# A change to a kernel

A Trainium2 kernel in raw Bass. Each change is traced through the code before it is run; then its result is given, and at the end why.

## The inputs

From the reference program:

~~~python
kernel_name = 'mk_adaln_d2_jaxref_r8_6ee58f'
~~~

The reference program's inputs, by name, type and shape:

~~~text
L0_attn_x_bld: float32 [32, 256, 128]
L0_attn_Wq: float32 [128, 16, 64]
L0_attn_Wkv_down: float32 [128, 32]
L0_attn_Wk_up: float32 [32, 16, 64]
L0_attn_Wv_up: float32 [32, 16, 64]
L0_attn_Wout: float32 [16, 64, 128]
L0_ffn_sg_w: float32 [256, 128]
L0_ffn_su_w: float32 [256, 128]
L0_ffn_sd_w: float32 [128, 256]
L0_ffn_router_w: float32 [8, 128]
L0_ffn_routing_bias: float32 [8]
L0_ffn_wg: float32 [8, 256, 128]
L0_ffn_wu: float32 [8, 256, 128]
L0_ffn_wd: float32 [8, 128, 256]
L0_c: float32 [32, 128]
L0_wmod: float32 [128, 768]
L1_attn_W_z: float32 [128, 128]
L1_attn_W_params: float32 [96, 128]
L1_attn_conv_w: float32 [128, 1, 4]
L1_attn_W_dt: float32 [128, 64]
L1_attn_b_dt: float32 [128]
L1_attn_A_log: float32 [128, 16]
L1_attn_D: float32 [128]
L1_attn_W_out: float32 [128, 128]
L1_ffn_W_r: float32 [128, 128]
L1_ffn_W_k: float32 [128, 128]
L1_ffn_W_v: float32 [128, 128]
L1_ffn_mu_r: float32 [128]
L1_ffn_mu_k: float32 [128]
L1_c: float32 [32, 128]
L1_wmod: float32 [128, 768]
~~~

## The kernel

This version passes the check below. Parts that the changes do not touch are left out, as marked.

~~~python
from contextlib import ExitStack
import concourse.bass as bass
from concourse import mybir
P = 128
SEQ = 256
# ... lines 6 to 12 stand in the diff
PAIRS = HEADS // 2
GROUPS = HEADS // 4
NEXP = 8
NALL = NEXP + 1
NST = 16
RDT = 64
TAPS = 4
# ... lines 20 to 26 left out
AX = mybir.AxisListType.X
ds = bass.ds
SH_A, SC_A, GA, SH_B, SC_B, GB = range(6)
class Shared:
    pass
def constants(nc, ctx, S):
    def sb(name, shape, dt=F32):
        return ctx.enter_context(nc.sbuf_tensor(name, shape, dt))
    S.mod = [sb("mod0", [P, 6, NSEQ + PAD]), sb("mod1", [P, 6, NSEQ + PAD])]
    S.meanw = sb("meanw", [P, P])
    S.center = sb("center", [P, P])
    S.ident = sb("ident", [P, P])
    S.identb = sb("identb", [P, P], BF16)
    S.eps = sb("eps", [P, 1])
    S.spare = sb("spare", [P, 8])
def constants_and_modulation(nc, w, S, loads):
    with ExitStack() as loc:
        def lsb(name, shape, dt=F32):
            return loc.enter_context(nc.sbuf_tensor(name, shape, dt))
# ... lines 46 to 51 left out
        sem = lambda n: loc.enter_context(nc.semaphore(n))
        loaded, silu_done, mod_done, filled, gate_step = map(
            sem, ["loaded", "silu_done", "mod_done", "filled", "gate_step"])
        S.spent_from = loaded.num
        with nc.Block() as block:
            @block.sync
            def _(sp):
                for l in range(2):
                    sp.dma_start(cT[l][:], w[f"c{l}"]).then_inc(loaded, 16)
                    sp.dma_start(wmod[l][:], w[f"wmod{l}"]).then_inc(loaded, 16)
                for sem_loaded, dst, src in loads:
                    sp.dma_start(dst, src).then_inc(sem_loaded, 16)
            @block.scalar
            def _(act):
                act.wait_ge(loaded, 64)
                for l in range(2):
                    nc.scalar.activation(sc[l][:], cT[l][:], ACT.Silu).then_inc(silu_done, 1)
# ... lines 69 to 77 left out
            def _(pool):
# ... lines 79 to 85 left out
                nc.gpsimd.affine_select(out=S.ident[:], in_=S.ident[:], compare_op=ALU.not_equal, fill=1.0,
                                        base=0, pattern=[[-1, P]], channel_multiplier=1).then_inc(filled, 1)
# ... lines 88 to 115 left out
    sb = lambda name, shape: ctx.enter_context(nc.sbuf_tensor(name, shape, F32))
    S.wq = sb("wq", [HD, HEADS, P])
    S.wku = sb("wku", [HD, HEADS, LD])
    S.wvu = sb("wvu", [HD, HEADS, LD])
    S.wo = sb("wo", [HD, HEADS, P])
    S.wlat = sb("wlat", [P, 3, LD])
    return ([(S.wq[:], w["wqT"]), (S.wku[:], w["wkuT"]), (S.wvu[:], w["wvuT"]), (S.wo[:], w["wo"])]
            + [(S.wlat[:, r, :], w["wlat"]) for r in range(3)])
def attention(nc, w, S):
    with ExitStack() as ctx:
        def sb(name, shape, dt=F32):
            return ctx.enter_context(nc.sbuf_tensor(name, shape, dt))
# ... lines 128 to 136 left out
        lnv = sb("lnv", [P, SEQ])
        rstd = sb("rstd", [P, SEQ])
        H = sb("H", [P, 2, SEQ])
# ... lines 140 to 152 left out
        psQ, psC, psM, psY = pb("psQ", 1), pb("psC", 1), pb("psM", 1), pb("psY", 1)
        with ExitStack() as pre:
            sem = lambda n: pre.enter_context(nc.semaphore(n))
# ... lines 156 to 204 left out
        S.spent = range(S.spent_from, nm_out.num + 1)
# ... lines 206 to 208 left out
        mod = S.mod[0]
        with nc.Block() as block:
# ... lines 211 to 217 left out
                def var(n):
                    pe.wait_ge(sq_done, n + 1)
                    nc.tensor.matmul(psM[:, 0:SEQ], S.meanw[:], sq[:], start=True, stop=True).then_inc(var_done, 1)
# ... lines 221 to 383 left out
                def square(n):
                    act.wait_ge(xc_done, n + 1)
                    nc.scalar.activation(sq[:], xc[:], ACT.Square).then_inc(sq_done, 1)
                def inv_std(n):
                    act.wait_ge(var_done, n + 1)
                    nc.scalar.activation(lnv[:], psM[:, 0:SEQ], ACT.Ln, bias=S.eps[:, 0:1]).then_inc(lnv_done, 1)
                    act.wait_ge(lnv_done, n + 1)
                    nc.scalar.activation(rstd[:], lnv[:], ACT.Exp, scale=-0.5).then_inc(rstd_done, 1)
# ... lines 392 to 454 left out
            def _(pool):
                def causal(n, p):
                    pool.wait_ge(exp_done, n * PAIRS + (p + 1 + EXP0))
                    near = prob[:, p % 4, :].rearrange("p (b k q) -> p b k q", b=3, k=2)[:, 0:3:2, :, :]
                    nc.gpsimd.affine_select(out=near, in_=near, compare_op=ALU.is_ge, fill=zero, base=0,
                                            pattern=[[0, 2], [0, 2], [1, P]], channel_multiplier=-1
# ... lines 461 to 466 left out
            def _(dve):
# ... lines 468 to 471 left out
                def normalize(n, par):
# ... lines 473 to 477 left out
                def latent_lo(n, par):
                    dve.wait_ge(lat_hi, n + 1)
                    rows = slice(LD, 2 * LD)
# ... lines 481 to 507 left out
                def residual(n):
                    dve.wait_ge(y_done, n + 1)
                    x = S.X[:, ds(n * SEQ, SEQ)]
                    nc.vector.scalar_tensor_tensor(x, psY[:, 0:SEQ], mod[:, GA, ds(n, 1)], x, ALU.mult, ALU.add
                                                   ).then_inc(x_done, 1)
# ... lines 513 to 532 left out
                def step(n, par, left=2):
# ... lines 534 to 562 left out
MT = 512
NT = TOK // MT
SPT = MT // SEQ
UNITS = 2 * NALL
LEAD = 4
SUB = MT // P
def moe_weights(nc, ctx, w, S):
    sb = lambda name, shape: ctx.enter_context(nc.sbuf_tensor(name, shape, F32))
    S.raw = [sb(n, [P, NALL, 2, P]) for n in ("rawG", "rawU")]
    S.WD = sb("WD", [P, NALL, 2, P])
    S.router = sb("router", [P, NEXP])
    S.rbias = sb("rbias", [P, SUB, NEXP])
# ... lines 575 to 580 left out
CAP = TOK + MT
BLOCKS = 2 * TOK // MT + NEXP
EMPTY = NEXP * CAP
ALLROWS = EMPTY + NEXP * MT
WORK = BLOCKS
SLOT, WEIGHT = P, P + 1
ROWW = P + 2
# ... lines 588 to 590 left out
def moe(nc, w, S):
    rows_in = nc.dram_tensor("rows_in", [ALLROWS, ROWW], F32, kind="Internal").ap()
    rows_out = nc.dram_tensor("rows_out", [OUTROWS, P], F32, kind="Internal").ap()
    with ExitStack() as ctx:
        def sb(name, shape, dt=F32):
            return ctx.enter_context(nc.sbuf_tensor(name, shape, dt))
        raw = S.raw + [S.WD]
        I32 = mybir.dt.int32
        W = sb("W_m", [P, NALL, 3, 2, 2, P], F32R)
        base = sb("base_m", [P, NEXP])
        ends = sb("ends_m", [P, NEXP], I32)
        block_e = sb("block_e", [P, WORK + 4], I32)
        block_r = sb("block_r", [P, WORK + 4], I32)
        with ExitStack() as plan:
            plan_sb = lambda name, shape, dt=F32: plan.enter_context(nc.sbuf_tensor(name, shape, dt))
            T = Shared()
            T.upto = plan_sb("upto", [P, NEXP, NEXP])
            T.limit = plan_sb("limit", [P, NEXP, NT])
            T.jj = plan_sb("jj", [P, WORK + 4])
# ... lines 610 to 624 stand in the diff
        def pb(name, n):
            return ctx.enter_context(nc.psum_tensor(name, [P, n, 512], F32))
        bias = S.rbias
        tri = sb("tri", [P, NEXP, NEXP])
        before = sb("before", [P, P], BF16)
# ... lines 630 to 648 stand in the diff
        pr = sb("pr", [P, SUB, NEXP])
        beats = sb("beats", [P, SUB, NEXP, NEXP])
        ties = sb("ties", [P, SUB, NEXP, NEXP])
        rank = sb("rank", [P, SUB, NEXP])
        mask = sb("mask_m", [P, 2, SUB, NEXP], BF16)
        away = sb("away", [P, 2, SUB, NEXP])
        pick = sb("pick", [P, SUB, NEXP])
        psum2 = sb("psum2", [P, SUB])
        wt = sb("wt", [P, 2, SUB, NEXP])
# ... lines 658 to 662 left out
        psX, psM, psT = pb("psX_m", 1), pb("psM_m", 1), pb("psT_m", 2)
        psG, psU, psY = pb("psG_m", 1), pb("psU_m", 1), pb("psY_d", 1)
        psR = pb("psR_m", 1)
        with ExitStack() as pre:
            sem = lambda n: pre.enter_context(nc.semaphore(n))
            high_w, filled = map(sem, ["m_high", "m_filled"])
# ... lines 669 to 675 stand in the diff
                    nc.gpsimd.memset(tri[:], 1.0)
                    nc.gpsimd.memset(T.upto[:], 1.0)
                    nc.gpsimd.memset(before[:], 1.0)
                    nc.gpsimd.memset(every[:], 1.0)
                    for e in range(NEXP):
                        nc.gpsimd.memset(T.off[:, e:e + 1], float(e * CAP))
                    nc.gpsimd.tensor_copy(look[:, 0:P], S.ident[:]).then_inc(filled, 1)
                    pool.wait_ge(filled, 1)
                    nc.gpsimd.tensor_copy(slots[:], number[:])
                    nc.gpsimd.tensor_copy(T.jj[:], T.jint[:])
                    nc.gpsimd.tensor_copy(T.limit[:], T.limint[:])
                    nc.gpsimd.affine_select(out=tri[:], in_=tri[:], compare_op=ALU.is_ge, fill=0.0, base=-1,
                                            pattern=[[1, NEXP], [-1, NEXP]], channel_multiplier=0)
                    nc.gpsimd.affine_select(out=T.upto[:], in_=T.upto[:], compare_op=ALU.is_ge, fill=0.0, base=0,
                                            pattern=[[1, NEXP], [-1, NEXP]], channel_multiplier=0)
                    nc.gpsimd.affine_select(out=before[:], in_=before[:], compare_op=ALU.is_ge, fill=0.0, base=-1,
                                            pattern=[[1, P]], channel_multiplier=-1).then_inc(filled, 1)
                    pool.wait_ge(filled, 2)
                    pool.wait_ge(S.loaded_moe, S.count_moe)
                    nc.gpsimd.tensor_copy(base[:], T.off[:])
                    nc.gpsimd.tensor_copy(look[:, P:], S.router[:])
                @block.scalar
# ... lines 698 to 722 stand in the diff
            @block.tensor
            def _(pe):
                def centered(t, first=False):
                    if not first:
                        pe.wait_ge(xn_done, t)
                    nc.tensor.matmul(psX[:, 0, :], S.center[:], S.X[:, ds(t * MT, MT)], start=True, stop=True
                                     ).then_inc(xc_done, 1)
                def var(t):
                    pe.wait_ge(sq_done, t + 1)
                    nc.tensor.matmul(psM[:, 0, :], S.meanw[:], sq[:], start=True, stop=True).then_inc(var_done, 1)
                def token_rows(t, par, first=False):
                    pe.wait_ge(h_done, t + 1)
# ... lines 735 to 741 left out
                    last.then_inc(tok_done, 1)
                def counts(t, par):
                    pe.wait_ge(route, t * ROUTE + ROUTE)
                    pe.wait_ge(place, t * PLACE + PLACE0)
# ... lines 746 to 756 left out
                def up(t, par, h, first=False):
                    if h == 0:
                        pe.wait_ge(lo_done, t + 1)
                    if not first:
                        pe.wait_ge(t_done, t * 2 + h)
# ... lines 762 to 767 left out
                def down(t, par, first=False):
                    if not first:
                        pe.wait_ge(x_done, t)
                    for h in range(2):
                        pe.wait_ge(tl_done, t * 2 + h + 1)
                        wh, wl = W[:, NEXP, 2, 0, h, :], W[:, NEXP, 2, 1, h, :]
                        nc.tensor.matmul(psY[:, 0, :], wl, th[:, par, h, :], start=(h == 0), stop=False)
# ... lines 775 to 802 stand in the diff
                    act.wait_ge(xc_done, t + 1)
# ... lines 804 to 812 stand in the diff
                        act.wait_ge(sent[at_t], sends * 16 * 2 * SUB)
                    for k in range(2):
                        nc.scalar.copy(HT[:, at_t, k, :, 0:P].rearrange("p (b c) x -> p b c x", b=2),
                                       halves(psT[:, :, 0:2 * (P + NEXP)])[:, :, :, 0:P])
                    nc.scalar.copy(HT[:, at_t, :, :, SLOT], slots[:, ds(t * SUB, SUB), :].rearrange("p s k -> p k s")
                                   ).then_inc(ht_done, 1)
                def exp_logits(t):
                    act.wait_ge(lg_done, t + 1)
                    nc.scalar.activation(elg[:], lg[:], ACT.Exp, scale=-1.0).then_inc(pr_done, 1)
                def high_part(t, par):
                    act.wait_ge(h_done, t + 1)
# ... lines 824 to 872 stand in the diff
                    for s in range(SUB):
                        for k in range(2):
                            nc.gpsimd.indirect_dma_start(
                                rows_in[:, :], bass.IndirectOffsetOnAxis(ap=idx[:, t % 4, k, s:s + 1], axis=0),
                                HT[:, t % 4, k, s, :], None).then_inc(sent[t % 4], 16)
                for i in range(4):
# ... lines 879 to 895 stand in the diff
                    dve.wait_ge(hi_done, t + 1)
# ... lines 897 to 906 stand in the diff
                    for s in range(SPT):
                        x = S.X[:, ds((t * SPT + s) * SEQ, SEQ)]
                        last = nc.vector.scalar_tensor_tensor(x, psY[:, 0, s * SEQ:(s + 1) * SEQ],
                                                              mod[:, GB, ds(t * SPT + s, 1)], x, ALU.mult, ALU.add)
                    last.then_inc(x_done, 1)
                def add_bias(t, first=False):
# ... lines 913 to 915 left out
                    nc.vector.tensor_tensor(lg[:].rearrange("p (b c) e -> p b c e", b=2),
                                            halves(psT[:, :, 0:2 * (P + NEXP)])[:, :, :, P:],
                                            bias[:].rearrange("p (b c) e -> p b c e", b=2), ALU.add).then_inc(lg_done, 1)
                def choose(t, par):
# ... lines 920 to 922 left out
                    nc.vector.tensor_scalar(elg[:], elg[:], 1.0, None, ALU.add).then_inc(route, 1)
# ... lines 924 to 932 left out
                    nc.vector.tensor_tensor(beats[:], beats[:], ties[:], ALU.add).then_inc(route, 1)
# ... lines 934 to 946 left out
                def rows(t, par, at_t):
                    dve.wait_ge(count_done, t + 1)
                    dve.wait_ge(place, t * PLACE + PLACE0)
                    nc.vector.tensor_tensor(at[:], psR[:, 0, 0:SUB * NEXP].rearrange("p (s e) -> p s e", s=SUB),
                                            base[:].unsqueeze(1).broadcast_to(shape4), ALU.add).then_inc(place, 1)
                    dve.wait_ge(place, t * PLACE + PLACE0 + 1)
                    nc.vector.tensor_tensor(base[:], base[:], psR[:, 0, SUB * NEXP:(SUB + 1) * NEXP], ALU.add
                                            ).then_inc(place, 1)
                    nc.vector.tensor_tensor(low[:], at[:], away[:, par, :, :], ALU.add)
                    nc.vector.tensor_tensor(high[:], at[:], away[:, par, :, :], ALU.subtract).then_inc(place, 1)
                    dve.wait_ge(place, t * PLACE + PLACE0 + 3)
                    nc.vector.tensor_reduce(dest[:, 0, :], low[:], AX, ALU.min)
                    nc.vector.tensor_reduce(dest[:, 1, :], high[:], AX, ALU.max).then_inc(place, 1)
                    dve.wait_ge(place, t * PLACE + PLACE0 + 4)
                    dve.wait_ge(ht_done, t + 1)
                    nc.vector.tensor_copy(idx[:, at_t, :, :], dest[:]).then_inc(place, 1)
                    for k in range(2):
                        last = nc.vector.tensor_tensor(hit[:, k, :, :], at[:],
                                                       dest[:, k, :].unsqueeze(2).broadcast_to(shape4), ALU.is_equal)
                    last.then_inc(place, 1)
                    dve.wait_ge(place, t * PLACE + PLACE0 + 6)
                    nc.vector.tensor_tensor(hit[:], hit[:], wt[:, par, :, :].unsqueeze(1).broadcast_to([P, 2, SUB, NEXP]),
                                            ALU.mult).then_inc(place, 1)
# ... lines 970 to 1063 stand in the diff
            return ctx.enter_context(nc.sbuf_tensor(name, shape, dt))
        def pb(name, n):
            return ctx.enter_context(nc.psum_tensor(name, [P, n, 512], F32))
        wgu = sb("wgu", [P, 2, 2, 2, 2, P], F32R)
        wdn = sb("wdn", [P, 2, 2, 2, P], F32R)
        rows = sb("rows_b", [P, 4, SUB, ROWW])
        slot = sb("slot_b", [P, 4, SUB], mybir.dt.int32)
# ... lines 1071 to 1073 left out
        sg = sb("sg_b", [P, 2, MT])
        tt = sb("tt_b", [P, 2, MT])
        th = sb("th_b", [P, 2, 2, MT], F32R)
        tl = sb("tl_b", [P, 2, 2, MT], F32R)
        yc = sb("yc_b", [P, MT])
        yr = sb("yr_b", [P, 2, SUB, P])
        psI, psG, psU, psY, psO = pb("psI", 1), pb("psG", 2), pb("psU", 2), pb("psY_m", 1), pb("psO", 1)
        names = ["in_done", "hi_done", "lo_done", "gu_done", "silu_done", "t_done", "th_done", "tl_done",
                 "down_done", "yc_done", "out_done", "yr_done", "wgu_done", "wdn_done", "slot_done"]
        (in_done, hi_done, lo_done, gu_done, silu_done, t_done, th_done, tl_done,
         down_done, yc_done, out_done, yr_done, wgu_done, wdn_done, slot_done) = [
             ctx.enter_context(nc.semaphore("e_" + n)) for n in names]
        got = [ctx.enter_context(nc.semaphore(f"e_got{i}")) for i in range(4)]
        put = [ctx.enter_context(nc.semaphore(f"e_put{i}")) for i in range(2)]
# ... lines 1088 to 1092 left out
        with nc.Block() as block:
# ... lines 1094 to 1120 left out
            def _(pe):
# ... lines 1122 to 1128 left out
                def up(b, u, h, first=False):
# ... lines 1130 to 1140 left out
                def down(b, u):
# ... lines 1142 to 1223 left out
                def gate_up(b, h, first=False):
                    dve.wait_ge(silu_done, b * 2 + h + 1)
                    if not first:
                        dve.wait_ge(tl_done, b * 2 + h - 1)
                    nc.vector.tensor_tensor(tt[:, h, :], sg[:, h, :], psU[:, h, :], ALU.mult).then_inc(t_done, 1)
                def product_low(b, u, h):
                    dve.wait_ge(th_done, b * 2 + h + 1)
                    nc.vector.tensor_tensor(tl[:, u % 2, h, :], tt[:, h, :], th[:, u % 2, h, :], ALU.subtract
                                            ).then_inc(tl_done, 1)
# ... lines 1233 to 1270 left out
        def sb(name, shape, dt=F32):
            return ctx.enter_context(nc.sbuf_tensor(name, shape, dt))
# ... lines 1273 to 1275 left out
        sum_done, x_done = [ctx.enter_context(nc.semaphore("c_" + n)) for n in ("sum_done", "x_done")]
        took = [ctx.enter_context(nc.semaphore(f"c_took{i}")) for i in range(DEEP)]
        mod = S.mod[0]
        with nc.Block() as block:
            @block.sync
            def _(sp):
                for t in range(NT):
                    if t >= DEEP:
                        sp.wait_ge(sum_done, t - DEEP + 1)
                    sp.dma_start(routed[:, t % DEEP, :, :, :], rows_out[2 * t * MT:2 * (t + 1) * MT, :].rearrange(
                        "(s p k) c -> p s k c", p=P, k=2)).then_inc(took[t % DEEP], 16)
# ... lines 1287 to 1314 left out
    sb = lambda name, shape: ctx.enter_context(nc.sbuf_tensor(name, shape, F32))
    S.wz = sb("wz", [P, P])
    S.wdd = sb("wdd", [P, P])
    S.wc = sb("wc", [P, 8, NST])
    S.wdt = sb("wdt", [P, P])
    S.wout = sb("wout_s", [P, P])
    S.conv = sb("conv", [P, TAPS])
    S.bdt = sb("bdt", [P, 1])
    S.dskip = sb("dskip", [P, 1])
    S.alog = sb("alog", [P, NST])
# ... lines 1325 to 1330 left out
        def sb(name, shape, dt=F32):
            return ctx.enter_context(nc.sbuf_tensor(name, shape, dt))
# ... lines 1333 to 1344 left out
        xn = sb("xn_s", [P, MT])
        sq = sb("sq_s", [P, MT])
        lnv = sb("lnv_s", [P, MT])
        rstd = sb("rstd_s", [P, MT])
        H = sb("H_s", [P, SPT, TAPS - 1 + SEQ])
# ... lines 1350 to 1354 left out
        part = sb("part_s", [P, SPT * ROW])
# ... lines 1356 to 1374 left out
        psX, psM, psC, psY, psD = pb("psX_s", 1), pb("psM_s", 1), pb("psC_s", 2), pb("psY_s", 2), pb("psD_s", 2)
# ... lines 1376 to 1411 left out
                def _(act):
                    act.wait_ge(S.loaded_mamba, S.count_mamba)
                    nc.scalar.activation(ea[:], alog[:], ACT.Exp).then_inc(expd, 1)
# ... lines 1415 to 1417 left out
                    def after(ins):
                        n[0] += 1
                        ins.then_inc(vstep, 1)
                        dve.wait_ge(vstep, n[0])
# ... lines 1422 to 1447 left out
                def _(pe):
                    pe.wait_ge(vstep, 5)
                    nc.tensor.transpose(psM[0:4 * NST, 0, 0:P], cs4[:].rearrange("p r n -> p (r n)"), S.ident[:])
                    nc.tensor.matmul(psX[:, 0, 0:NST], onesq[:], is_small[:], start=True, stop=True).then_inc(made, 1)
# ... lines 1452 to 1464 left out
        mod = S.mod[1]
# ... lines 1466 to 1470 left out
                def centered(t, first=False):
                    if not first:
                        pe.wait_ge(sz_done, t)
                    nc.tensor.matmul(psX[:, 0, :], S.center[:], S.X[:, ds(t * MT, MT)],
                                     start=True, stop=True).then_inc(xc_done, 1)
                def var(t, first=False):
                    pe.wait_ge(sq_done, t + 1)
                    if not first:
                        pe.wait_ge(gd_done, t - 1)
                    nc.tensor.matmul(psM[:, 0, :], S.meanw[:], sq[:], start=True, stop=True).then_inc(var_done, 1)
# ... lines 1481 to 1552 left out
                def square(t):
                    act.wait_ge(xc_done, t + 1)
                    nc.scalar.activation(sq[:], psX[:, 0, :], ACT.Square).then_inc(sq_done, 1)
                def inv_std(t):
                    act.wait_ge(var_done, t + 1)
                    nc.scalar.activation(lnv[:], psM[:, 0, :], ACT.Ln, bias=S.eps[:, 0:1]).then_inc(lnv_done, 1)
                    act.wait_ge(lnv_done, t + 1)
                    nc.scalar.activation(rstd[:], lnv[:], ACT.Exp, scale=-0.5).then_inc(rstd_done, 1)
# ... lines 1561 to 1703 left out
                def normalize(t):
                    dve.wait_ge(rstd_done, t + 1)
                    nc.vector.tensor_tensor(xn[:], psX[:, 0, :], rstd[:], ALU.mult).then_inc(xn_done, 1)
# ... lines 1707 to 1797 left out
    sb = lambda name, shape: ctx.enter_context(nc.sbuf_tensor(name, shape, F32))
    S.wr, S.wk, S.wv = sb("wr_r", [P, P]), sb("wk_r", [P, P]), sb("wv_r", [P, P])
    S.mu = sb("mu", [P, 2])
# ... lines 1801 to 1804 left out
        def sb(name, shape, dt=F32):
            return ctx.enter_context(nc.sbuf_tensor(name, shape, dt))
# ... lines 1807 to 1812 left out
        lnv = sb("lnv_r", [P, MT])
        rstd = sb("rstd_r", [P, MT])
        xn = sb("xn_r", [P, MT])
        H = sb("H_r", [P, SPT, 1 + SEQ])
# ... lines 1817 to 1826 left out
        psX, psM, psR, psK, psV = pb("psX_r", 2), pb("psM_r", 1), pb("psR_r", 2), pb("psK_r", 1), pb("psV_r", 1)
        with nc.Block() as block:
            @block.vector
            def _(dve):
                nc.vector.memset(H[:, :, 0:1], 0.0)
                nc.vector.memset(one[:], 1.0)
                dve.wait_ge(S.loaded_rwkv, S.count_rwkv)
                nc.vector.tensor_scalar(nmu[:], mu[:], -1.0, 1.0, ALU.mult, ALU.add)
# ... lines 1835 to 1841 left out
        mod = S.mod[1]
        with nc.Block() as block:
            @block.sync
            def _(sp):
                with nc.sync.Fori(0, NT) as n:
                    sp.wait_ge(x_done, n + 1)
                    sp.dma_start(S.out[:, ds(n * MT, MT)], S.X[:, ds(n * MT, MT)]).then_inc(stored, 16)
                sp.wait_ge(stored, 16 * NT)
            @block.tensor
            def _(pe):
                def centered(t, par):
                    pe.wait_ge(xn_done, t - 1 + XN0)
                    nc.tensor.matmul(psX[:, par, :], S.center[:], S.X[:, ds(t * MT, MT)],
                                     start=True, stop=True).then_inc(xc_done, 1)
                def var(t):
                    pe.wait_ge(sq_done, t + 1)
                    pe.wait_ge(lnv_done, t + LV0)
                    nc.tensor.matmul(psM[:, 0, :], S.meanw[:], sq[:], start=True, stop=True).then_inc(var_done, 1)
# ... lines 1860 to 1883 left out
                def square(t, par):
                    act.wait_ge(xc_done, t + 1)
                    nc.scalar.activation(sq[:], psX[:, par, :], ACT.Square).then_inc(sq_done, 1)
# ... lines 1887 to 1889 left out
                def inv_std(t):
                    act.wait_ge(lnv_done, t + 1 + LV0)
                    nc.scalar.activation(rstd[:], lnv[:], ACT.Exp, scale=-0.5).then_inc(rstd_done, 1)
# ... lines 1893 to 1950 left out
                def normalize(t, par):
                    dve.wait_ge(rstd_done, t + 1)
                    nc.vector.tensor_tensor(xn[:], psX[:, par, :], rstd[:], ALU.mult).then_inc(xn_done, 1)
# ... lines 1954 to 2001 left out
    S = Shared()
    S.out = out
    sem = lambda name: ctx.enter_context(nc.semaphore(name))
    with ExitStack() as ctx:
        S.X = ctx.enter_context(nc.sbuf_tensor("X", [P, TOK + PAD * SEQ], F32))
        S.loaded_x = [sem("loaded_x0"), sem("loaded_x1")]
        S.loaded_att, S.loaded_moe, S.loaded_mamba, S.loaded_rwkv = map(
            sem, ["loaded_att", "loaded_moe", "loaded_mamba", "loaded_rwkv"])
        moe_loads, mamba_loads, rwkv_loads = (moe_weights(nc, ctx, w, S), mamba_weights(nc, ctx, w, S),
                                              rwkv_weights(nc, ctx, w, S))
        S.count_moe, S.count_mamba, S.count_rwkv = (16 * len(moe_loads), 16 * len(mamba_loads),
                                                    16 * len(rwkv_loads))
# ... lines 2014 to 2033 left out
    down = lambda a: np.ascontiguousarray(np.moveaxis(np.swapaxes(a, -1, -2).reshape(a.shape[:-2] + (2, P, P)), -2, 0))
# ... lines 2035 to 2065 left out
~~~

## The check

Each version is built for the chip and then run in the instruction-level simulator with its race detector on. The run must end, and the outputs must be finite and agree with the reference within bounds. A version can fail by a data race, a semaphore race, a deadlock, NaN or inf, wrong values, a read of memory that it has not written, or a refusal by the build. The simulator fills memory that was never written with NaN and refuses most reads of bytes that still belong to an earlier tile. The race detector takes semaphore waits and drains, with what follows from them, as order. Queue order serves between TensorE's matmuls and transposes, except in the row-tile case below; on another engine it does not order a compute instruction's write after an earlier compute instruction's read, whatever the distance. It also counts as data races, when nothing orders them, two engines on one PSUM bank and 32-partition quadrant, reads included; two matmuls from different row tiles of one tiling mode into one bank and quadrant; and two Pool instructions in which different Q7 cores both read or both write the same 16 partitions, the cores being counted from each operand's start partition. A wait on an engine's compute instruction covers its earlier compute instructions. Most reads of SBUF or PSUM bytes last written under another tensor's name are refused, padding included.

## Change 1, to the kernel above

~~~diff
--- before.py
+++ after.py
@@ -6,7 +6,7 @@
 NSEQ = 32
 TOK = NSEQ * SEQ
 FIRST = 4 * SEQ
-PAD = 8
+PAD = 6
 HEADS = 16
 LD = 32
 HD = 64
@@ -610,15 +610,22 @@
             T.jint = plan_sb("jint", [P, WORK + 4], I32)
             T.limint = plan_sb("limint", [P, NEXP, NT], I32)
             T.off = plan_sb("off_m", [P, NEXP])
-            T.zeros = plan_sb("zeros_b", [P, SUB, P])
-            T.tails = plan_sb("tails", [P, 2 * NEXP, SUB, 2])
+            T.tails = plan_sb("tails", [P, NEXP, SUB, ROWW])
+            T.ends_e = plan_sb("ends_e", [P, NEXP, SUB, 2])
+            T.cnt = plan_sb("cnt_b", [P, NEXP])
+            T.more = plan_sb("more", [P, NEXP, NT])
+            T.nb = plan_sb("nb", [P, NEXP])
+            T.cum3 = plan_sb("cum3", [P, NEXP, NEXP])
+            T.cum = plan_sb("cum", [P, NEXP])
+            T.past = plan_sb("past", [P, WORK + 4, NEXP])
+            T.gone = plan_sb("gone", [P, WORK + 4, NEXP])
+            T.ej, T.skip, T.rj, T.part = [plan_sb(n, [P, WORK + 4]) for n in ("ej", "skip_b", "rj", "part_b")]
             T.spill = plan_sb("spill", [P, 2 * NEXP, SUB], I32)
             T.cleared = plan.enter_context(nc.semaphore("b_cleared"))
-            dispatch(nc, w, S, rows_in, raw, W, base, T)
-            plan_blocks(nc, S, rows_in, base, ends, block_e, block_r, T)
+            dispatch(nc, w, S, rows_in, raw, W, base, ends, block_e, block_r, T)
         expert_blocks(nc, S, rows_in, rows_out, W, block_e, block_r)
     combine(nc, S, rows_out)
-def dispatch(nc, w, S, rows_in, raw, W, base, T):
+def dispatch(nc, w, S, rows_in, raw, W, base, ends, block_e, block_r, T):
     with ExitStack() as ctx:
         def sb(name, shape, dt=F32):
             return ctx.enter_context(nc.sbuf_tensor(name, shape, dt))
@@ -630,19 +637,17 @@
         every = sb("every", [P, P], BF16)
         look = sb("look", [P, P + NEXP])
         sq = sb("sq_m", [P, MT])
-        lnv = sb("lnv_m", [P, MT])
         rstd = sb("rstd_m", [P, MT])
-        xn = sb("xn_m", [P, MT])
         H = sb("H_m", [P, 2, MT])
         Hh = sb("Hh_m", [P, 2, MT], F32R)
         Hl = sb("Hl_m", [P, 2, MT], F32R)
-        sg = sb("sg_m", [P, 2, MT])
-        tt = sb("tt_m", [P, 2, MT])
+        sg = sb("sg_m", [P, MT])
+        tt = sb("tt_m", [P, MT])
         th = sb("th_m", [P, 2, 2, MT], F32R)
         tl = sb("tl_m", [P, 2, 2, MT], F32R)
         HT = sb("HT_m", [P, 4, 2, SUB, ROWW])
-        number = sb("number", [P, (NT + 4) * SUB, 2], mybir.dt.int32)
-        slots = sb("slots", [P, (NT + 4) * SUB, 2])
+        number = sb("number", [P, NT * SUB, 2], mybir.dt.int32)
+        slots = sb("slots", [P, NT * SUB, 2])
         idx = sb("idx_m", [P, 4, 2, SUB], mybir.dt.int32)
         lg = sb("lg", [P, SUB, NEXP])
         elg = sb("elg", [P, SUB, NEXP])
@@ -669,7 +674,8 @@
             with nc.Block() as block:
                 @block.gpsimd
                 def _(pool):
-                    nc.gpsimd.iota(number[:], pattern=[[2 * P, (NT + 4) * SUB], [1, 2]], base=0, channel_multiplier=2)
+                    nc.gpsimd.sem_clear(S.spent)
+                    nc.gpsimd.iota(number[:], pattern=[[2 * P, NT * SUB], [1, 2]], base=0, channel_multiplier=2)
                     nc.gpsimd.iota(T.spill[:], pattern=[[MT, 2 * NEXP], [P, SUB]], base=DUMP, channel_multiplier=1)
                     nc.gpsimd.iota(T.jint[:], pattern=[[1, WORK + 4]], base=0, channel_multiplier=0)
                     nc.gpsimd.iota(T.limint[:], pattern=[[0, NEXP], [MT, NT]], base=0, channel_multiplier=0)
@@ -698,25 +704,32 @@
                 def _(act):
                     act.wait_ge(S.loaded_moe, S.count_moe)
                     for i, t in enumerate(raw):
-                        nc.scalar.copy(W[:, :, i, 0, :, :], t[:]).then_inc(high_w, 1)
+                        nc.scalar.copy(W[:, NEXP, i, 0, :, :], t[:, NEXP, :, :]).then_inc(high_w, 1)
                 @block.vector
                 def _(dve):
                     for i, t in enumerate(raw):
                         dve.wait_ge(high_w, i + 1)
-                        nc.vector.tensor_tensor(W[:, :, i, 1, :, :], t[:], W[:, :, i, 0, :, :], ALU.subtract)
+                        nc.vector.tensor_tensor(W[:, NEXP, i, 1, :, :], t[:, NEXP, :, :], W[:, NEXP, i, 0, :, :],
+                                                ALU.subtract)
         names = ["xc_done", "sq_done", "var_done", "lnv_done", "rstd_done", "xn_done", "h_done", "hi_done", "lo_done",
                  "tok_done", "lg_done", "ht_done", "pr_done", "route", "count_done", "place", "gu_done", "silu_done",
-                 "t_done", "th_done", "tl_done", "down_done", "x_done", "tails_done"]
+                 "t_done", "th_done", "tl_done", "down_done", "x_done", "tails_done", "wh_done", "step", "ends_done"]
         (xc_done, sq_done, var_done, lnv_done, rstd_done, xn_done, h_done, hi_done, lo_done,
          tok_done, lg_done, ht_done, pr_done, route, count_done, place, gu_done, silu_done,
-         t_done, th_done, tl_done, down_done, x_done, tails_done) = [
+         t_done, th_done, tl_done, down_done, x_done, tails_done, wh_done, step, ends_done) = [
              ctx.enter_context(nc.semaphore("m_" + n)) for n in names]
         sent = [ctx.enter_context(nc.semaphore(f"m_sent{i}")) for i in range(4)]
         ROUTE, PLACE, PLACE0 = 11, 9, 1
         mod = S.mod[0]
         shape4 = [P, SUB, NEXP]
         big4 = [P, SUB, NEXP, NEXP]
-        FIRST_H, FIRST_T, FIRST_X = 3, 3, 4
+        LAST = NT - 4
+        def there(t):
+            return not isinstance(t, int) or t < NT
+        def tail(engine, queue, e):
+            end = engine.value_load(ends[0:1, e:e + 1], min_val=e * CAP, max_val=e * CAP + TOK)
+            queue.dma_start(rows_in[ds(end, MT), :].rearrange("(s p) c -> p s c", p=P), T.tails[:, e, :, :]
+                            ).then_inc(T.cleared, 16)
         def halves(t):
             return t.rearrange("p b (c x) -> p b c x", c=2)
         with nc.Block() as block:
@@ -775,28 +788,40 @@
                         nc.tensor.matmul(psY[:, 0, :], wh, th[:, par, h, :], start=False, stop=False)
                         last = nc.tensor.matmul(psY[:, 0, :], wh, tl[:, par, h, :], start=False, stop=(h == 1))
                     last.then_inc(down_done, 1)
-                for t in range(3):
-                    centered(t, first=(t == 0))
-                    var(t)
-                    if t < 2:
-                        token_rows(t, t, first=(t == 0))
-                        for h in range(2):
-                            up(t, t, h, first=(t == 0 and h == 0))
-                    if t == 1:
-                        down(0, 0, first=True)
+                centered(0, first=True)
+                var(0)
+                centered(1)
+                token_rows(0, 0, first=True)
+                var(1)
+                centered(2)
+                token_rows(1, 1)
+                var(2)
+                counts(0, 0)
+                up(0, 0, 0, first=True)
+                up(0, 0, 1)
+                up(1, 1, 0)
+                down(0, 0, first=True)
+                up(1, 1, 1)
                 centered(3)
                 var(3)
-                counts(0, 0)
-                with nc.tensor.Fori(0, NT // 2) as j:
-                    for par in range(2):
-                        n = j * 2 + par
+                def turn(n, par):
+                    if there(n + 2):
+                        token_rows(n + 2, par)
                         up(n + 2, par, 0)
+                    if there(n + 1):
                         down(n + 1, 1 - par)
-                        token_rows(n + 2, par)
+                    if there(n + 2):
                         up(n + 2, par, 1)
+                    if there(n + 1):
+                        counts(n + 1, 1 - par)
+                    if there(n + 4):
                         centered(n + 4)
                         var(n + 4)
-                        counts(n + 1, 1 - par)
+                with nc.tensor.Fori(0, LAST // 2) as j:
+                    for par in range(2):
+                        turn(j * 2 + par, par)
+                for n in range(LAST, NT):
+                    turn(n, n % 2)
             @block.scalar
             def _(act):
                 def square(t):
@@ -804,9 +829,9 @@
                     nc.scalar.activation(sq[:], psX[:, 0, :], ACT.Square).then_inc(sq_done, 1)
                 def inv_std(t):
                     act.wait_ge(var_done, t + 1)
-                    nc.scalar.activation(lnv[:], psM[:, 0, :], ACT.Ln, bias=S.eps[:, 0:1]).then_inc(lnv_done, 1)
+                    nc.scalar.activation(rstd[:], psM[:, 0, :], ACT.Ln, bias=S.eps[:, 0:1]).then_inc(lnv_done, 1)
                     act.wait_ge(lnv_done, t + 1)
-                    nc.scalar.activation(rstd[:], lnv[:], ACT.Exp, scale=-0.5).then_inc(rstd_done, 1)
+                    nc.scalar.activation(rstd[:], rstd[:], ACT.Exp, scale=-0.5).then_inc(rstd_done, 1)
                 def row_copy(t, at_t, sends):
                     act.wait_ge(tok_done, t + 1)
                     if sends is not None:
@@ -824,49 +849,74 @@
                     nc.scalar.copy(Hh[:, par, :], H[:, par, :]).then_inc(hi_done, 1)
                 def silu(t, h):
                     act.wait_ge(gu_done, t * 2 + h + 1)
-                    nc.scalar.activation(sg[:, h, :], psG[:, 0, :], ACT.Silu).then_inc(silu_done, 1)
+                    nc.scalar.activation(sg[:], psG[:, 0, :], ACT.Silu).then_inc(silu_done, 1)
                 def product_high(t, par, h):
                     act.wait_ge(t_done, t * 2 + h + 1)
-                    nc.scalar.copy(th[:, par, h, :], tt[:, h, :]).then_inc(th_done, 1)
-                def shared_half(t, par):
+                    nc.scalar.copy(th[:, par, h, :], tt[:]).then_inc(th_done, 1)
+                def shared_half(t, par, between):
                     for h in range(2):
                         silu(t, h)
+                        if h == 1 and between:
+                            high_part(t + 1, 1 - par)
                         product_high(t, par, h)
                 nc.scalar.preload_act_table_set("natural_log_exp_and_others")
-                for t in range(3):
-                    square(t)
-                    inv_std(t)
-                    high_part(t, t % 2)
-                    if t < 2:
-                        row_copy(t, t, None)
-                        exp_logits(t)
-                        shared_half(t, t)
+                square(0)
+                inv_std(0)
+                square(1)
+                high_part(0, 0)
+                row_copy(0, 0, None)
+                inv_std(1)
+                exp_logits(0)
+                square(2)
+                high_part(1, 1)
+                row_copy(1, 1, None)
+                inv_std(2)
+                exp_logits(1)
+                shared_half(0, 0, False)
+                shared_half(1, 1, True)
+                nc.scalar.preload_act_table_set("natural_log_exp_and_others")
                 square(3)
                 inv_std(3)
-                def turn(t, u, sends):
-                    shared_half(t, u % 2)
-                    high_part(t + 1, (u + 1) % 2)
-                    square(t + 2)
-                    row_copy(t, u, sends)
-                    inv_std(t + 2)
-                    exp_logits(t)
+                def turn(n, u, sends):
+                    if there(n + 2):
+                        row_copy(n + 2, (u + 2) % 4, sends)
+                        shared_half(n + 2, u % 2, there(n + 3))
+                        nc.scalar.preload_act_table_set("natural_log_exp_and_others")
+                    if there(n + 4):
+                        square(n + 4)
+                        inv_std(n + 4)
+                    if there(n + 2):
+                        exp_logits(n + 2)
                 for u in range(4):
-                    turn(u + 2, (u + 2) % 4, 1 if u >= 2 else None)
-                with nc.scalar.Fori(1, NT // 4) as j:
+                    turn(u, u, 1 if u >= 2 else None)
+                with nc.scalar.Fori(1, LAST // 4) as j:
                     for u in range(4):
-                        turn(j * 4 + u + 2, (u + 2) % 4, j + (u + 2) // 4)
+                        turn(j * 4 + u, u, j + (u + 2) // 4)
+                for u in range(4):
+                    turn(LAST + u, u, LAST // 4 + (u + 2) // 4)
+                for i, t in enumerate(raw):
+                    nc.scalar.copy(W[:, 0:NEXP, i, 0, :, :], t[:, 0:NEXP, :, :]).then_inc(wh_done, 1)
+                act.wait_ge(ends_done, 1)
+                for e in range(1, NEXP, 2):
+                    tail(nc.scalar, act, e)
             @block.sync
             def _(sp):
                 sp.wait_ge(tails_done, 1)
                 for n in range(NEXP):
                     here = rows_in[EMPTY + n * MT:EMPTY + (n + 1) * MT, :].rearrange("(s p) c -> p s c", p=P)
-                    sp.dma_start(here[:, :, 0:P], T.zeros[:]).then_inc(T.cleared, 16)
-                    sp.dma_start(here[:, :, P:], T.tails[:, NEXP + n, :, :]).then_inc(T.cleared, 16)
+                    sp.dma_start(here[:, :, 0:P], T.tails[:, n, :, 0:P]).then_inc(T.cleared, 16)
+                    sp.dma_start(here[:, :, P:], T.ends_e[:, n, :, :]).then_inc(T.cleared, 16)
+                sp.wait_ge(ends_done, 1)
+                for e in range(0, NEXP, 2):
+                    tail(nc.sync, sp, e)
+                sp.wait_ge(T.cleared, 16 * 3 * NEXP)
             @block.gpsimd
             def _(pool):
-                nc.gpsimd.memset(T.zeros[:], 0.0)
-                nc.gpsimd.memset(T.tails[:, :, :, 1], 0.0)
-                nc.gpsimd.tensor_copy(T.tails[:, :, :, 0], T.spill[:]).then_inc(tails_done, 1)
+                nc.gpsimd.memset(T.tails[:, :, :, 0:SLOT], 0.0)
+                nc.gpsimd.memset(T.tails[:, :, :, WEIGHT], 0.0)
+                nc.gpsimd.memset(T.ends_e[:, :, :, 1], 0.0)
+                nc.gpsimd.tensor_copy(T.ends_e[:, :, :, 0], T.spill[:, NEXP:, :])
+                nc.gpsimd.tensor_copy(T.tails[:, :, :, SLOT], T.spill[:, 0:NEXP, :]).then_inc(tails_done, 1)
                 for t in range(NT):
                     pool.wait_ge(ht_done, t + 1)
                     pool.wait_ge(place, t * PLACE + PLACE0 + PLACE)
@@ -879,17 +929,16 @@
                     pool.wait_ge(sent[i], 16 * 2 * SUB * NT // 4)
             @block.vector
             def _(dve):
-                def normalize(t, par, first=False, early=False):
+                def normalize(t, par, early=False):
                     dve.wait_ge(rstd_done, t + 1)
-                    if not first:
-                        dve.wait_ge(h_done, t)
-                    nc.vector.tensor_tensor(xn[:], psX[:, 0, :], rstd[:], ALU.mult).then_inc(xn_done, 1)
+                    if not early:
+                        dve.wait_ge(tok_done, t - 1)
+                    h = H[:, par, :]
+                    nc.vector.tensor_tensor(h, psX[:, 0, :], rstd[:], ALU.mult).then_inc(xn_done, 1)
                     dve.wait_ge(xn_done, t + 1)
-                    if not first and not early:
-                        dve.wait_ge(tok_done, t - 1)
                     for s in range(SPT):
-                        cols = slice(s * SEQ, (s + 1) * SEQ)
-                        last = nc.vector.tensor_scalar(H[:, par, cols], xn[:, cols], mod[:, SC_B, ds(t * SPT + s, 1)],
+                        cols = h[:, s * SEQ:(s + 1) * SEQ]
+                        last = nc.vector.tensor_scalar(cols, cols, mod[:, SC_B, ds(t * SPT + s, 1)],
                                                        mod[:, SH_B, ds(t * SPT + s, 1)], ALU.mult, ALU.add)
                     last.then_inc(h_done, 1)
                 def low_part(t, par):
@@ -897,10 +946,10 @@
                     nc.vector.tensor_tensor(Hl[:, par, :], H[:, par, :], Hh[:, par, :], ALU.subtract).then_inc(lo_done, 1)
                 def gate_up(t, h):
                     dve.wait_ge(silu_done, t * 2 + h + 1)
-                    nc.vector.tensor_tensor(tt[:, h, :], sg[:, h, :], psU[:, 0, :], ALU.mult).then_inc(t_done, 1)
+                    nc.vector.tensor_tensor(tt[:], sg[:], psU[:, 0, :], ALU.mult).then_inc(t_done, 1)
                 def product_low(t, par, h):
                     dve.wait_ge(th_done, t * 2 + h + 1)
-                    nc.vector.tensor_tensor(tl[:, par, h, :], tt[:, h, :], th[:, par, h, :], ALU.subtract
+                    nc.vector.tensor_tensor(tl[:, par, h, :], tt[:], th[:, par, h, :], ALU.subtract
                                             ).then_inc(tl_done, 1)
                 def residual(t):
                     dve.wait_ge(down_done, t + 1)
@@ -970,94 +1019,80 @@
                     dve.wait_ge(place, t * PLACE + PLACE0 + 7)
                     nc.vector.tensor_reduce(HT[:, at_t, :, :, WEIGHT], hit[:], AX, ALU.add).then_inc(place, 2)
                 nc.vector.memset(S.spare[:, 0:1], 0.0).then_inc(place, PLACE0)
-                for t in range(3):
-                    normalize(t, t % 2, first=(t == 0), early=(t < 2))
-                    low_part(t, t % 2)
-                    if t < 2:
-                        add_bias(t, first=(t == 0))
-                        if t == 0:
-                            choose(0, 0)
-                        for h in range(2):
-                            gate_up(t, h)
-                            product_low(t, t, h)
+                normalize(0, 0, early=True)
+                low_part(0, 0)
+                add_bias(0, first=True)
+                normalize(1, 1, early=True)
+                choose(0, 0)
+                low_part(1, 1)
+                add_bias(1)
+                gate_up(0, 0)
+                product_low(0, 0, 0)
+                gate_up(0, 1)
+                product_low(0, 0, 1)
+                normalize(2, 0)
+                gate_up(1, 0)
+                product_low(1, 1, 0)
                 residual(0)
-                with nc.vector.Fori(0, NT // 4) as j:
+                gate_up(1, 1)
+                low_part(2, 0)
+                product_low(1, 1, 1)
+                def turn(n, u):
+                    par = u % 2
+                    rows(n, par, u)
+                    if there(n + 1):
+                        choose(n + 1, 1 - par)
+                    if there(n + 2):
+                        gate_up(n + 2, 0)
+                    if there(n + 1):
+                        residual(n + 1)
+                    if there(n + 2):
+                        product_low(n + 2, par, 0)
+                    if there(n + 3):
+                        normalize(n + 3, 1 - par)
+                    if there(n + 2):
+                        gate_up(n + 2, 1)
+                    if there(n + 3):
+                        low_part(n + 3, 1 - par)
+                    if there(n + 2):
+                        product_low(n + 2, par, 1)
+                        add_bias(n + 2)
+                with nc.vector.Fori(0, LAST // 4) as j:
                     for u in range(4):
-                        n, par = j * 4 + u, u % 2
-                        rows(n, par, u)
-                        gate_up(n + 2, 0)
-                        product_low(n + 2, par, 0)
-                        residual(n + 1)
-                        gate_up(n + 2, 1)
-                        normalize(n + 3, 1 - par)
-                        choose(n + 1, 1 - par)
-                        product_low(n + 2, par, 1)
-                        low_part(n + 3, 1 - par)
-                        add_bias(n + 2)
-def plan_blocks(nc, S, rows_in, base, ends, block_e, block_r, T):
-    with ExitStack() as ctx:
-        def sb(name, shape, dt=F32):
-            return ctx.enter_context(nc.sbuf_tensor(name, shape, dt))
-        sem = lambda n: ctx.enter_context(nc.semaphore(n))
-        step, ends_done = map(sem, ["b_step", "b_ends"])
-        cnt = sb("cnt_b", [P, NEXP])
-        more = sb("more", [P, NEXP, NT])
-        nb = sb("nb", [P, NEXP])
-        cum3 = sb("cum3", [P, NEXP, NEXP])
-        cum = sb("cum", [P, NEXP])
-        COUNT = WORK + 4
-        past = sb("past", [P, COUNT, NEXP])
-        gone = sb("gone", [P, COUNT, NEXP])
-        ej = sb("ej", [P, COUNT])
-        skip = sb("skip_b", [P, COUNT])
-        rj = sb("rj", [P, COUNT])
-        part = sb("part_b", [P, COUNT])
-        with nc.Block() as block:
-            @block.gpsimd
-            def _(pool):
-                nc.gpsimd.sem_clear(S.spent)
-            @block.vector
-            def _(dve):
-                n = [0]
+                        turn(j * 4 + u, u)
+                for u in range(4):
+                    turn(LAST + u, u)
+                done = [0]
                 def after(ins):
-                    n[0] += 1
+                    done[0] += 1
                     ins.then_inc(step, 1)
-                    dve.wait_ge(step, n[0])
+                    dve.wait_ge(step, done[0])
+                dve.wait_ge(place, NT * PLACE + PLACE0)
                 nc.vector.tensor_copy(ends[:], base[:]).then_inc(ends_done, 1)
-                after(nc.vector.tensor_tensor(cnt[:], base[:], T.off[:], ALU.subtract))
-                after(nc.vector.tensor_tensor(more[:], cnt[:].unsqueeze(2).broadcast_to([P, NEXP, NT]), T.limit[:], ALU.is_gt))
-                after(nc.vector.tensor_reduce(nb[:], more[:], AX, ALU.add))
-                after(nc.vector.tensor_tensor(cum3[:], T.upto[:], nb[:].unsqueeze(1).broadcast_to([P, NEXP, NEXP]), ALU.mult))
-                after(nc.vector.tensor_reduce(cum[:], cum3[:], AX, ALU.add))
-                wide = [P, COUNT, NEXP]
-                after(nc.vector.tensor_tensor(past[:], cum[:].unsqueeze(1).broadcast_to(wide),
+                after(nc.vector.tensor_tensor(T.cnt[:], base[:], T.off[:], ALU.subtract))
+                after(nc.vector.tensor_tensor(T.more[:], T.cnt[:].unsqueeze(2).broadcast_to([P, NEXP, NT]), T.limit[:],
+                                              ALU.is_gt))
+                after(nc.vector.tensor_reduce(T.nb[:], T.more[:], AX, ALU.add))
+                after(nc.vector.tensor_tensor(T.cum3[:], T.upto[:], T.nb[:].unsqueeze(1).broadcast_to([P, NEXP, NEXP]),
+                                              ALU.mult))
+                after(nc.vector.tensor_reduce(T.cum[:], T.cum3[:], AX, ALU.add))
+                wide = [P, WORK + 4, NEXP]
+                after(nc.vector.tensor_tensor(T.past[:], T.cum[:].unsqueeze(1).broadcast_to(wide),
                                               T.jj[:].unsqueeze(2).broadcast_to(wide), ALU.is_le))
-                nc.vector.tensor_tensor(gone[:], past[:], nb[:].unsqueeze(1).broadcast_to(wide), ALU.mult)
-                after(nc.vector.tensor_reduce(ej[:], past[:], AX, ALU.add))
-                after(nc.vector.tensor_reduce(skip[:], gone[:], AX, ALU.add))
-                after(nc.vector.tensor_tensor(part[:], T.jj[:], skip[:], ALU.subtract))
-                after(nc.vector.tensor_scalar(part[:], part[:], float(MT), None, ALU.mult))
-                after(nc.vector.scalar_tensor_tensor(rj[:], ej[:], float(CAP), part[:], ALU.mult, ALU.add))
-                after(nc.vector.tensor_scalar(rj[:], rj[:], float(ALLROWS - MT), None, ALU.min))
-                after(nc.vector.tensor_scalar(ej[:], ej[:], float(NEXP - 1), None, ALU.min))
-                nc.vector.tensor_copy(block_e[:], ej[:])
-                nc.vector.tensor_copy(block_r[:], rj[:])
-            def tail(engine, queue, e):
-                end = engine.value_load(ends[0:1, e:e + 1], min_val=e * CAP, max_val=e * CAP + TOK)
-                here = rows_in[ds(end, MT), :].rearrange("(s p) c -> p s c", p=P)
-                queue.dma_start(here[:, :, 0:P], T.zeros[:]).then_inc(T.cleared, 16)
-                queue.dma_start(here[:, :, P:], T.tails[:, e, :, :]).then_inc(T.cleared, 16)
-            @block.sync
-            def _(sp):
-                sp.wait_ge(ends_done, 1)
-                for e in range(0, NEXP, 2):
-                    tail(nc.sync, sp, e)
-                sp.wait_ge(T.cleared, 16 * 4 * NEXP)
-            @block.scalar
-            def _(act):
-                act.wait_ge(ends_done, 1)
-                for e in range(1, NEXP, 2):
-                    tail(nc.scalar, act, e)
+                nc.vector.tensor_tensor(T.gone[:], T.past[:], T.nb[:].unsqueeze(1).broadcast_to(wide), ALU.mult)
+                after(nc.vector.tensor_reduce(T.ej[:], T.past[:], AX, ALU.add))
+                after(nc.vector.tensor_reduce(T.skip[:], T.gone[:], AX, ALU.add))
+                after(nc.vector.tensor_tensor(T.part[:], T.jj[:], T.skip[:], ALU.subtract))
+                after(nc.vector.tensor_scalar(T.part[:], T.part[:], float(MT), None, ALU.mult))
+                after(nc.vector.scalar_tensor_tensor(T.rj[:], T.ej[:], float(CAP), T.part[:], ALU.mult, ALU.add))
+                after(nc.vector.tensor_scalar(T.rj[:], T.rj[:], float(ALLROWS - MT), None, ALU.min))
+                after(nc.vector.tensor_scalar(T.ej[:], T.ej[:], float(NEXP - 1), None, ALU.min))
+                nc.vector.tensor_copy(block_e[:], T.ej[:])
+                nc.vector.tensor_copy(block_r[:], T.rj[:])
+                for i, t in enumerate(raw):
+                    dve.wait_ge(wh_done, i + 1)
+                    nc.vector.tensor_tensor(W[:, 0:NEXP, i, 1, :, :], t[:, 0:NEXP, :, :], W[:, 0:NEXP, i, 0, :, :],
+                                            ALU.subtract)
 def expert_blocks(nc, S, rows_in, rows_out, W, block_e, block_r):
     with ExitStack() as ctx:
         def sb(name, shape, dt=F32):
~~~

### Trace

1. The hunks in order.
 - `PAD` 8 to 6: sizes of `S.X` and `S.mod`.
 - Plan tensors: `T.zeros` goes, `T.tails` becomes `[P, NEXP, SUB, ROWW]`, and `T.ends_e`, `T.cnt` to `T.part` arrive. `plan_blocks` folds into `dispatch`.
 - `lnv` and `xn` go, `sg` and `tt` shrink to one `[P, MT]` slot, `number` and `slots` lose four tiles.
 - `sem_clear(S.spent)` moves to the first Pool block.
 - The W split is cut: shared expert first, the eight routed ones at the end.
 - New semaphores `wh_done`, `step`, `ends_done`; new `there`, `tail`, `LAST = 12`.
 - PE, ACT, SP, Pool and DVE orders are rewritten. `inv_std` and `normalize` work in place in `rstd` and `H`.
 - The block-planning code now sits at the end of the DVE stream.

2. Space, in bytes per partition.
 - Persistent: X is 9728*4 = 38912; the MoE weights 27808; Mamba's printed 2648; RWKV's printed 1544; constants 3652. Together 74564.
 - W is 55296 and base, ends and block tables are 416, giving 130276.
 - T: tails 16640, past and gone 2816, the rest 3744, together 23200, giving 153476.
 - Printed `dispatch` tensors come to 59312, giving 212788.
 - `at`, `low`, `high`, `dest` and `hit` are used but their declarations are left out. From their use they need about 672, giving about 213460.
 - The Trainium skill's SBUF page puts trn2 at 224 KiB active less a 16 KiB scratch, about 208 KiB or 212992. The estimate is 468 over that nominal figure, with five declarations inferred. A refusal is therefore a real possibility, not settled by printed declarations alone.

3. Do the new end guards leave counts consistent? NT is 16. PE `turn(n)` does `up(n+2)`, `down(n+1)`, `counts(n+1)`, `centered(n+4)`. The loop covers n = 0..11, so `centered(15)` comes at n = 11. Turns 12 and 13 still do `up(14)` and `up(15)`. Turn 14 does `down(15)` and `counts(15)`; turn 15 does nothing. DVE `rows(15)` is at n = 15 and `residual(15)` at n = 14. ACT's last `row_copy(15)` is at n = 13. The totals agree.

4. Can the prologue deadlock? PE `counts(0)` needs `route` 11 and `place` 1. DVE reaches `choose(0,0)` after `normalize(1)`, which needs `rstd_done` 2. ACT gives that after `row_copy(0)`, which needs `token_rows(0)`, issued before `var(1)`. `centered(2)` needs `xn_done` 2, and that does not depend on `counts`. `down(0)` needs `tl_done` 2, produced by `product_low(0,0,1)` before `normalize(2)`. No cycle appears in these printed lines.

5. In-place `rstd`: the next Ln write must follow `normalize`'s read. `square(t+1)` waits on `xc_done`, whose matmul waits `xn_done, t+1`. That increment belongs to the reading instruction, so the read has completed.

6. In-place `H`: the first write increments `xn_done` and DVE waits `xn_done, t + 1` before the `tensor_scalar` pair. The slot's previous token-row reads are covered by `dve.wait_ge(tok_done, t - 1)`.

7. `sg` with one slot: `silu(t, 1)` overwrites what `gate_up(t, 0)` reads. Between the two silus stands `product_high(t, par, 0)`, waiting `t_done, t * 2 + 1`, the increment on that `gate_up`. The next tile's `silu(t+1, 0)` follows `product_high(t, par, 1)` likewise.

8. `tt` with one slot. `gate_up(t, h)` writes it; ACT `product_high` and DVE `product_low` read it. For ACT's read, `product_low` waits `th_done, t * 2 + h + 1` before the next `gate_up`. That half is ordered.

9. What orders DVE's own read in `product_low(0, 0, 0)` before the write in `gate_up(0, 1)`? The prologue issues
 `gate_up(0, 0)`, `product_low(0, 0, 0)`, `gate_up(0, 1)`.
 The last waits only `silu_done` >= 2. Following that back: `silu(0, 1)` waits `gu_done` 2; `up(0, 0, 1)` waits `t_done` >= 1, and that increment is on `gate_up(0, 0)`, issued before `product_low(0, 0, 0)`. ACT's preceding `product_high(0, 0, 0)` also waits `t_done` 1. `tl_done` 1, the only increment on the read, is waited by `down(0)`, which PE issues after `up(1, 1, 0)`. No chain from the read reaches the write. Queue order on DVE does not order a write after an earlier read under this check.

10. Did the old layout have this gap? It used `tt[:, h, :]`. Before `gate_up(t+1, 0)`, `up(t+1, h=0)` waited `t_done` 2t+2, on `gate_up(t, 1)`, which follows `product_low(t, 0)`. A wait on an engine's compute instruction covers its earlier compute instructions, so two slots were safe. One slot shortens the distance past that cover. The expert phase, also with two slots, carries an explicit `dve.wait_ge(tl_done, b * 2 + h - 1)`.

11. Other trips. For tile 1, `product_low(1, 1, 0)`, `residual(0)`, `gate_up(1, 1)`: `residual(0)` waits `down_done` 1, and `down(0)` saw only `tl_done` 2, while the read is number 3. The gap is open again. In a middle turn `normalize(n+3)` lies between and its self-wait on `xn_done` covers the read. At n = 13 `there(16)` is false, so `product_low(15, 1, 0)` is followed directly by `gate_up(15, 1)`: open once more.

12. The tail DMAs write rows `end..end+MT`, while scatters may still fly; scatters of that expert go below `end` and CAP = TOK + MT keeps experts apart. `ends_done` follows `place` = NT*9+1, the last `rows`. The EMPTY rows are disjoint too.

13. T.tails as DMA source: Pool fills columns 0..127, 129 and 128, and the third has `tails_done`, covering the earlier writes. ACT's tail waits only `ends_done`, but DVE's `place` chain does not involve Pool's `tails_done`. SP waits `tails_done` itself. For ACT no printed line supplies the order, so this is a second possible unordered access.

14. `W[:, 0:NEXP, i, 1]` waits `wh_done` i+1, matching the copies. Whether other phases need more than `PAD` 6 rests on left-out loops, as does semaphore numbering for the moved clear.

15. Weighing: if the space fits, the `tt` overwrite in the first tile is unordered on every schedule and is met first; ACT's tail source is a later gap. The rival is a build refusal from a total near or just above 208 KiB, which depends on unprinted declarations. The forecast is a data race on `tt`, between DVE's `product_low(0, 0, 0)` read and `gate_up(0, 1)` write.

Verdict before the run: it fails with a data race (chance of passing: 8 in 100).

### Result

The version was refused by the build.

~~~text
AssertionError: ran out of SBUF while allocating tensor wt (dt.float32[128, 2, 4, 8]); need 256B, have 16B (base=229328, top=229344)
  line 2064, in build: stage(nc, w, S)
  line 625, in moe: dispatch(nc, w, S, rows_in, raw, W, base, ends, block_e, block_r, T)
  line 662, in dispatch: wt = sb("wt", [P, 2, SUB, NEXP])
  line 631, in sb: return ctx.enter_context(nc.sbuf_tensor(name, shape, dt))
~~~

## Trying a fix

Step 2 foresaw it: `wt` needs 256 B with 16 left; its five inferred tensors need 672 more, so about 912 are missing, against the new plan tensors. `T.gone` (1408) can reuse `T.past` after `T.ej` is reduced. Waits close the gaps of steps 9, 11 and 13.

~~~diff
--- before.py
+++ after.py
@@ -619,5 +619,4 @@
             T.cum = plan_sb("cum", [P, NEXP])
             T.past = plan_sb("past", [P, WORK + 4, NEXP])
-            T.gone = plan_sb("gone", [P, WORK + 4, NEXP])
             T.ej, T.skip, T.rj, T.part = [plan_sb(n, [P, WORK + 4]) for n in ("ej", "skip_b", "rj", "part_b")]
             T.spill = plan_sb("spill", [P, 2 * NEXP, SUB], I32)
@@ -897,4 +896,5 @@
                 for i, t in enumerate(raw):
                     nc.scalar.copy(W[:, 0:NEXP, i, 0, :, :], t[:, 0:NEXP, :, :]).then_inc(wh_done, 1)
+                act.wait_ge(tails_done, 1)
                 act.wait_ge(ends_done, 1)
                 for e in range(1, NEXP, 2):
@@ -947,4 +947,6 @@
                 def gate_up(t, h):
                     dve.wait_ge(silu_done, t * 2 + h + 1)
+                    if h == 1:
+                        dve.wait_ge(tl_done, t * 2 + 1)
                     nc.vector.tensor_tensor(tt[:], sg[:], psU[:, 0, :], ALU.mult).then_inc(t_done, 1)
                 def product_low(t, par, h):
@@ -1080,7 +1082,7 @@
                 after(nc.vector.tensor_tensor(T.past[:], T.cum[:].unsqueeze(1).broadcast_to(wide),
                                               T.jj[:].unsqueeze(2).broadcast_to(wide), ALU.is_le))
-                nc.vector.tensor_tensor(T.gone[:], T.past[:], T.nb[:].unsqueeze(1).broadcast_to(wide), ALU.mult)
                 after(nc.vector.tensor_reduce(T.ej[:], T.past[:], AX, ALU.add))
-                after(nc.vector.tensor_reduce(T.skip[:], T.gone[:], AX, ALU.add))
+                after(nc.vector.tensor_tensor(T.past[:], T.past[:], T.nb[:].unsqueeze(1).broadcast_to(wide), ALU.mult))
+                after(nc.vector.tensor_reduce(T.skip[:], T.past[:], AX, ALU.add))
                 after(nc.vector.tensor_tensor(T.part[:], T.jj[:], T.skip[:], ALU.subtract))
                 after(nc.vector.tensor_scalar(T.part[:], T.part[:], float(MT), None, ALU.mult))
~~~

Removing 1408 B covers the roughly 912 missing and leaves about 496, if the left-out declarations are the five inferred ones. The in-place product follows the completed `T.ej` read, and `after` orders the next reduction. `tl_done` 2t+1 comes from `product_low(t, par, 0)`, always issued before `gate_up(t, 1)`, so that wait cannot block. Pool's `tails_done` depends on nothing later. The main risk is a further fault in the rewritten orders, such as a left-out wait, or a later phase needing more than `PAD` 6. Chance of passing: 72 in 100.

The patched version passed the check.

The run confirms that the build finds room with `T.gone` gone and that the in-place product gives right values; the patched version was not run on a chip. The patch cures the fault. The product now waits for the `T.ej` reduction. The 672 and 496 B rest on left-out declarations. No run tested the `tl_done` or `tails_done` waits alone, so neither is proven needed. Writing `T.more` over `T.limit` could have freed 512 B more.

## Why change 1 failed

All tensors whose stacks are open together must fit. Before the change, `plan_blocks` allocated its 4384 B of planning tensors in its own stack, after `dispatch` had closed its own; now they stay live beside all of the buffers of `dispatch`. With 16128 B more for `T.tails` and 256 for `T.ends_e`, 20768 B are added against 12640 saved: a net growth of 8128 B.

On a chip. The build refuses this version, so no program exists and nothing reaches a chip.

The trace in hindsight. Step 2 reached the fault, and its sums recount correctly; step 15 went wrong by ranking it as a "rival" below the `tt` race. A build refusal comes before any simulated race. Step 2 had 213460 B against 212992 B, already over, and called the refusal "not settled by printed declarations alone".

The printed tensors before `wt` sum to 212532 B. With the 16384 B scratch that the Trainium skill's SBUF page gives, that is 228916, 412 B below the message's base; the message does not say what makes up the 412. The top is 32 B under 224 KiB. Those two amounts and step 2's 468 make up nearly the whole shortfall.

The single-slot `tt` gap of steps 9 and 11 was never run by itself: the build refused the failing version, and the patched version already carries the wait. Step 13 left out ACT's waits on `sent`, whose DMAs Pool issues after filling `T.tails`; whether they give the order was not run either.

To carry over. When a change merges a later phase's scratch tensors into an earlier scope, add up all tensors live together against 224 KiB less the 16 KiB scratch. If the sum already exceeds that, rank the build refusal ahead of any race.
